# A change to a kernel

A Trainium2 kernel in raw Bass. Each change is traced through the code before it is run; then its result is given, and at the end why.

## The inputs

From the reference program:

~~~python
kernel_name = 'mk_decoder_postln_d2_seqx_r8_f33d34'
~~~

The reference program's inputs, by name, type and shape:

~~~text
x: float32 [128, 64, 128]
ctx_1024: float32 [128, 64, 128]
pos_BxS2: int32 [128, 64]
mask_Bx1xSxS2_ff1: float32 [128, 1, 64, 64]
L0_attn_input_norm_w: float32 [128]
L0_attn_ffn_norm_w: float32 [128]
L0_attn_in_proj_W: float32 [128, 512]
L0_attn_conv_W: float32 [4, 1, 256]
L0_attn_conv_b: float32 [256]
L0_attn_dt_W: float32 [256, 256]
L0_attn_dt_b: float32 [256]
L0_attn_B_W: float32 [256, 64]
L0_attn_C_W: float32 [256, 64]
L0_attn_A_log: float32 [64]
L0_attn_out_proj_W: float32 [256, 128]
L0_attn_gate_W: float32 [128, 256]
L0_attn_up_W: float32 [128, 256]
L0_attn_down_W: float32 [256, 128]
L0_xattn_w_q: float32 [128, 128]
L0_xattn_b_q: float32 [128]
L0_xattn_w_k: float32 [128, 128]
L0_xattn_b_k: float32 [128]
L0_xattn_w_v: float32 [128, 128]
L0_xattn_b_v: float32 [128]
L0_xattn_w_o: float32 [128, 128]
L0_xattn_b_o: float32 [128]
L0_ffn_norm1_w: float32 [128]
L0_ffn_norm2_w: float32 [128]
L0_ffn_wq: float32 [128, 128]
L0_ffn_wk: float32 [128, 128]
L0_ffn_wv: float32 [128, 128]
L0_ffn_wo: float32 [128, 128]
L0_ffn_router_w: float32 [128, 8]
L0_ffn_sh_gate: float32 [128, 256]
L0_ffn_sh_up: float32 [128, 256]
L0_ffn_sh_down: float32 [256, 128]
L0_ffn_e_gate: float32 [8, 128, 256]
L0_ffn_e_up: float32 [8, 128, 256]
L0_ffn_e_down: float32 [8, 256, 128]
L1_attn_Wq: float32 [128, 1024]
L1_attn_Wk: float32 [128, 256]
L1_attn_Wv: float32 [128, 256]
L1_attn_Wo: float32 [1024, 128]
L1_xattn_wq_w: float32 [128, 128]
L1_xattn_wq_b: float32 [128]
L1_xattn_wk_w: float32 [128, 128]
L1_xattn_wk_b: float32 [128]
L1_xattn_wv_w: float32 [128, 128]
L1_xattn_wv_b: float32 [128]
L1_xattn_wo_w: float32 [128, 128]
L1_xattn_wo_b: float32 [128]
L1_ffn_in_proj_w: float32 [4, 384, 128]
L1_ffn_in_proj_b: float32 [4, 384]
L1_ffn_out_proj_w: float32 [4, 128, 128]
L1_ffn_out_proj_b: float32 [4, 128]
L1_ffn_ln1_w: float32 [4, 128]
L1_ffn_ln1_b: float32 [4, 128]
L1_ffn_lin1_w: float32 [4, 512, 128]
L1_ffn_lin1_b: float32 [4, 512]
L1_ffn_lin2_w: float32 [4, 128, 512]
L1_ffn_lin2_b: float32 [4, 128]
L1_ffn_ln2_w: float32 [4, 128]
L1_ffn_ln2_b: float32 [4, 128]
L1_ffn_gate_w: float32 [4, 128]
L1_ffn_gate_b: float32 [4]
~~~

## The kernel

This version passes the check below. Parts that the changes do not touch are left out, as marked.

~~~python
from contextlib import ExitStack
import numpy as np
import concourse.bass as bass
from concourse import mybir
F32 = mybir.dt.float32
BF16 = mybir.dt.bfloat16
I32 = mybir.dt.int32
ACT = mybir.ActivationFunctionType
ALU = mybir.AluOpType
AX = mybir.AxisListType
B, S, D = 128, 64, 128
TILES = B * S // 128
H8 = 16
LN_EPS = 1e-5
class Signal:
    def __init__(self, sem, per, unit=1):
        self.sem, self.per, self.unit = sem, per, unit
    def at(self, i, k=None):
        v = i * (self.per * self.unit) + ((self.per if k is None else k) * self.unit + 1)
        return max(v, 1) if isinstance(v, int) else v
class SlotSignal:
    def __init__(self, sems, per):
        self.sems, self.per = sems, per
    def of(self, u):
        return self.sems[u]
    def at(self, i, u):
        v = (i - u) * (8 * self.per) + (16 * self.per + 1)
        return max(v, 1) if isinstance(v, int) else v
class Stage:
    def __init__(self, nc, sems, mem, name):
        self.nc, self.mem, self.name, self.handles = nc, mem, name, []
        mem.callback(self.end)
    def end(self):
        self.nc.clear_and_free_semaphores(self.handles)
        self.nc.all_engine_barrier()
    def sb(self, name, shape, dt=F32):
        return self.mem.enter_context(self.nc.sbuf_tensor(f"{self.name}_{name}", shape, dt))
    def semaphore(self, name):
        sem = self.nc.alloc_semaphore(name=f"{self.name}_{name}")
        self.handles.append(sem)
        self.nc.gpsimd.sem_inc(sem, 1)
        return sem
    def counter(self, name, per=1):
        return Signal(self.semaphore(name), per)
    def dma_signal(self, name, per=1):
        return Signal(self.semaphore(name), per, 16)
    def slot_signal(self, name, per=1):
        return SlotSignal([self.semaphore(f"{name}{u}") for u in range(2)], per)
def bcast_rows(row, n=128):
# ... lines 50 to 55 stand in the diff
def attention8(nc, sems, ps, name, x_in, x_out, w, ctx=None, pre_norm=False, qkv_bias=False, rope=None,
               causal=False, mask=None, tail="ln"):
    QUADS = TILES // 2
    SCALE = 8.0 ** -0.5
    has_ctx = ctx is not None
    with ExitStack() as mem:
        st = Stage(nc, sems, mem, name)
        ident = st.sb("ident", [128, 128])
        wq = st.sb("wq", [128, 128])
        wk = st.sb("wk", [128, 128])
        wv = st.sb("wv", [128, 128])
# ... lines 67 to 96 left out
        if pre_norm:
# ... lines 98 to 104 left out
            loads.append((norm_w[:], w["norm_w"]))
        if qkv_bias:
# ... lines 107 to 110 left out
            loads += [(bq[:], w["bq"]), (bk[:], w["bk"]), (bo[:], bcast_rows(w["bo"]))]
            loads += [(bv[:, b, :], bcast_rows(w["bv"])) for b in range(4)]
        if rope:
# ... lines 114 to 117 left out
            cs = st.sb("cs", [128, 2, 2, 256])
# ... lines 119 to 127 left out
        if mask is not None:
            mk = st.sb("mk", [128, 2, 2, 64])
            dead = st.sb("dead", [128, 2048])
        if tail == "affine":
            lnw = st.sb("lnw", [128, 128])
            lnb = st.sb("lnb", [128, 128])
            loads += [(lnw[:], bcast_rows(w["lnw"])), (lnb[:], bcast_rows(w["lnb"]))]
        w_loaded = st.dma_signal("w_loaded", len(loads))
# ... lines 136 to 165 left out
        pT_done = st.counter("pT_done", 2)
        pT_ready = st.counter("pT_ready", 2)
        o_done = st.counter("o_done", 2)
        oT_ready = st.counter("oT_ready")
        y_done = st.counter("y_done")
        biased = st.counter("biased")
        TAIL = {"none": 0, "ln": 6, "affine": 8}[tail]
        res_taken = st.counter("res_taken")
        tailed = st.counter("tailed", max(TAIL, 1))
        rstd_ready = st.counter("rstd_ready", 2)
        S_ps = ps[:, 0:4, :]
        P_g = p[:].rearrange("p u (g t h k) -> p u g t h k", g=4, t=2, h=4)
        Y_ps = ps[:, 5, 256:512]
        lead_ps = ps[:, 4, :]
        with nc.Block() as block:
            @block.sync
            def _(sp):
                for dst, src in loads:
                    sp.dma_start(dst, src).then_inc(w_loaded.sem, 16)
                def lead(i, u):
                    sp.wait_ge(xT_done.sem, xT_done.at(i - 2))
                    sp.dma_start(x[:, u], tiles_of(x_in, i, 2)).then_inc(x_loaded.of(u), 16)
                    if has_ctx:
                        sp.dma_start(c[:, u], tiles_of(ctx, i, 2)).then_inc(c_loaded.of(u), 16)
# ... lines 190 to 196 stand in the diff
                        sp.dma_start(mk[:, u], mask[bass.ds(2 * i, 2)].rearrange("t p k -> p t k")).then_inc(
                            mk_loaded.of(u), 16)
                def trail(i, u):
                    if qkv_bias:
                        sp.wait_ge(biased.sem, biased.at(i - 2))
                    sp.wait_ge(res_taken.sem, res_taken.at(i - 2))
                    sp.dma_start(xr[:, u], tiles_of(x_in, i, 2)).then_inc(xr_loaded.of(u), 16)
                def store(i, u):
                    if tail == "none":
                        sp.wait_ge(res_taken.sem, res_taken.at(i))
                    else:
# ... lines 208 to 217 left out
                with sp.Fori(1, (QUADS - 2) // 2) as r:
# ... lines 219 to 229 left out
            def _(pe):
# ... lines 231 to 246 left out
                def project_qk(i):
# ... lines 248 to 251 left out
                    if rope:
# ... lines 253 to 256 left out
                def project_v(i):
                    if rope:
# ... lines 259 to 265 left out
                def scores(i, u):
                    if mask is not None:
# ... lines 268 to 271 left out
                    if rope:
# ... lines 273 to 334 left out
                pe.wait_ge(w_loaded.sem, w_loaded.at(0))
# ... lines 336 to 340 left out
                with pe.Fori(0, (QUADS - 2) // 2) as r:
# ... lines 342 to 349 left out
            def _(act):
                def take_x(i):
# ... lines 352 to 356 left out
                    nc.scalar.activation(kvT[:], kv.rearrange("p (b a k) -> p b a k", b=4, a=1).to_broadcast([128, 4, 2, 64]),
                                         ACT.Identity, scale=norm_w[:, 0:1] if pre_norm else 1.0).then_inc(xT_ready.sem, 1)
                def take_qk(i, u):
                    if rope:
# ... lines 361 to 383 left out
                def quad(i, u, lead, trail):
# ... lines 385 to 388 left out
                    if mask is None:
# ... lines 390 to 396 left out
                    if mask is not None:
                        exponentials(i, u)
                act.wait_ge(w_loaded.sem, w_loaded.at(0))
# ... lines 400 to 402 left out
                with act.Fori(0, (QUADS - 2) // 2) as r:
# ... lines 404 to 410 left out
            def _(pool):
# ... lines 412 to 416 left out
                def mask_heads(i, u):
                    pool.wait_ge(s_done.sem, s_done.at(i - 2))
                    if rope:
# ... lines 420 to 422 left out
                    nc.gpsimd.tensor_tensor(
                        km[:, u], kT[:].rearrange("p (b a k) -> p b a k", b=4, a=1).to_broadcast([128, 4, 4, 64]),
                        head_mask[:].rearrange("p (a h c) -> p a h c", a=1, c=1).to_broadcast([128, 4, 4, 64]),
                        ALU.mult).then_inc(km_ready.sem, 1)
                def normalise(i, u):
                    pool.wait_ge(rec_ready.sem, rec_ready.at(i))
                    v = p[:, u].rearrange("p (c k) -> p c k", k=64)
                    nc.gpsimd.tensor_tensor(v, v, rec[:].rearrange("p (c a) -> p c a", a=1).to_broadcast([128, 32, 64]),
                                            ALU.mult).then_inc(p_ready.sem, 1)
                def add_bias(i, u):
                    pool.wait_ge(xr_loaded.of(u), xr_loaded.at(i, u))
                    nc.gpsimd.tensor_tensor(xr[:, u], xr[:, u],
                                            bo[:].rearrange("p (a d) -> p a d", a=1).to_broadcast([128, 2, 128]),
# ... lines 436 to 458 left out
                pool.wait_ge(w_loaded.sem, w_loaded.at(0))
# ... lines 460 to 467 left out
                with pool.Fori(1, (QUADS - 4) // 2) as r:
# ... lines 469 to 480 left out
            def _(dve):
                def set_constants():
                    nc.vector.memset(vbd[:], 0.0).then_inc(consts_set.sem, 1)
                    if causal:
                        dve.wait_ge(w_loaded.sem, w_loaded.at(0))
# ... lines 486 to 506 left out
                def times_cos(i, u):
# ... lines 508 to 510 left out
                    for z, b in enumerate((bq, bk)):
                        nc.vector.scalar_tensor_tensor(qc[:, z], lead_ps[:, 256 * z:256 * z + 256], b[:, 0:1], cs[:, u, 0],
                                                       ALU.add, ALU.mult).then_inc(qk_taken.sem, 1)
                def rotate(i, u):
                    dve.wait_ge(qs_done.sem, qs_done.at(i))
                    for z, b in enumerate((bqs, bks)):
                        nc.vector.scalar_tensor_tensor(qs[:, z], lead_ps[:, 256 * z:256 * z + 256], b[:, 0:1], cs[:, u, 1],
# ... lines 518 to 536 left out
                def softmax_shift(i, u):
# ... lines 538 to 541 left out
                    if mask is not None:
                        dve.wait_ge(mk_loaded.of(u), mk_loaded.at(i, u))
                        for t in range(2):
                            m = mk[:, u, t].rearrange("p (a c k) -> p a c k", a=1, c=1).to_broadcast([128, 4, 4, 64])
# ... lines 546 to 556 left out
                    nc.vector.tensor_tensor(dst, src, top[:].rearrange("p (c a) -> p c a", a=1).to_broadcast([128, 32, 64]),
                                            ALU.subtract).then_inc(shifted.sem, 1)
# ... lines 559 to 586 left out
                def scale(i, u):
                    dve.wait_ge(rstd_ready.sem, rstd_ready.at(i))
                    dve.wait_ge(y_stored.of(u), y_stored.at(i - 2, u))
                    for t in range(2):
                        nc.vector.tensor_scalar(y[:, u, t], res[:, t], mv[:, t, 0:1], rstd[:, t:t + 1],
                                                ALU.subtract, ALU.mult).then_inc(tailed.sem, 1)
                    if tail == "affine":
                        dve.wait_ge(tailed.sem, tailed.at(i, 6))
                        nc.vector.tensor_tensor(y[:, u], y[:, u], lnw[:].rearrange("p (a d) -> p a d", a=1).to_broadcast(
                            [128, 2, 128]), ALU.mult).then_inc(tailed.sem, 1)
                        dve.wait_ge(tailed.sem, tailed.at(i, 7))
                        nc.vector.tensor_tensor(y[:, u], y[:, u], lnb[:].rearrange("p (a d) -> p a d", a=1).to_broadcast(
                            [128, 2, 128]), ALU.add).then_inc(tailed.sem, 1)
                def quad(i, u, lead, end=True, ahead=True):
# ... lines 601 to 607 left out
                    if lead and rope:
                        times_cos(i + 1, 1 - u)
                    sums(i, u)
                    if lead and rope:
# ... lines 612 to 617 left out
                dve.wait_ge(w_loaded.sem, w_loaded.at(0))
                dve.wait_ge(consts_set.sem, consts_set.at(0))
                if rope:
# ... lines 621 to 628 left out
                with dve.Fori(1, (QUADS - 4) // 2) as r:
# ... lines 630 to 638 left out
def mamba(nc, sems, ps, dram, x_in, x_out):
    CHUNKS, N, G = TILES // 4, 64, 2
    GROUPS = N // G
# ... lines 642 to 644 left out
    with ExitStack() as mem:
        st = Stage(nc, sems, mem, "mb")
        ident = st.sb("ident", [128, 128])
        sel = st.sb("sel", [128, N], BF16)
        sel_f = st.sb("sel_f", [128, N])
# ... lines 650 to 656 left out
        a_neg = st.sb("a_neg", [128, N])
# ... lines 658 to 686 left out
        loads = [(ident[:], dram["ident"]), (sel_f[:], dram["mb_sel"]), (norm_w[:], dram["mb_norm_w"]),
                 (w_in[:], dram["mb_in"]), (conv_w[:], dram["mb_conv_w"]), (conv_b[:], dram["mb_conv_b"]),
                 (w_dt[:], dram["mb_dt"]), (dt_b[:], dram["mb_dt_b"]), (w_bc[:], dram["mb_bc"]),
                 (a_neg[:], bcast_rows(dram["mb_a_log"])), (w_out[:], dram["mb_out"])]
        K = 2 * GROUPS
        w_loaded = st.dma_signal("w_loaded", len(loads))
# ... lines 693 to 714 left out
        b_done = st.counter("b_done", N)
        b_taken = st.counter("b_taken", N)
# ... lines 717 to 721 left out
        summed = st.counter("summed", K)
        gated = st.counter("gated", 2)
        out_done = st.counter("out_done")
        y_ready = st.counter("y_ready")
        def bcast_sel(n):
            return sel[:, n:n + 1].to_broadcast([128, 128])
        def loop(eng, chunk, first, last):
            first()
            chunk(0, 0, True, False)
            with eng.Fori(0, (CHUNKS - 2) // 2) as r:
                for v in range(2):
                    chunk(2 * r + (1 + v), (1 + v) % 2, True, True)
            chunk(CHUNKS - 1, (CHUNKS - 1) % 2, False, True)
            last(CHUNKS - 1, (CHUNKS - 1) % 2)
        with nc.Block() as block:
            @block.sync
            def _(sp):
                for dst, src in loads:
                    sp.dma_start(dst, src).then_inc(w_loaded.sem, 16)
                def load(i, u):
                    sp.wait_ge(y_ready.sem, y_ready.at(i - 2))
                    sp.dma_start(x[:, u], tiles_of(x_in, i, 4)).then_inc(x_loaded.of(u), 16)
                def store(i, u):
                    sp.wait_ge(y_ready.sem, y_ready.at(i))
                    sp.dma_start(tiles_of(x_out, i, 4), y[:, u]).then_inc(y_stored.of(u), 16)
                load(0, 0)
                load(1, 1)
                with sp.Fori(0, CHUNKS // 2 - 1) as r:
# ... lines 750 to 757 left out
            def _(pe):
# ... lines 759 to 825 left out
                def first():
                    pe.wait_ge(w_loaded.sem, w_loaded.at(0))
# ... lines 828 to 862 left out
            def _(act):
# ... lines 864 to 917 left out
                def first():
                    act.wait_ge(w_loaded.sem, w_loaded.at(0))
# ... lines 920 to 952 left out
            def _(pool):
# ... lines 954 to 958 left out
                def take_rest(i, u):
# ... lines 960 to 963 left out
                    nc.gpsimd.tensor_tensor(rest[:], bc[0:64], bc_hi[0:64, u], ALU.subtract).then_inc(rest_ready.sem, 1)
                    pool.wait_ge(rest_ready.sem, rest_ready.at(i, 1))
                def take_mid(i, u):
                    pool.wait_ge(u_ready.sem, u_ready.at(i - 1, 2 * 23 + 1))
                    nc.gpsimd.tensor_tensor(bc_hi[64:128, u], bc[64:128], bc_hi[64:128, u], ALU.subtract).then_inc(
                        rest_ready.sem, 1)
                    pool.wait_ge(rest_ready.sem, rest_ready.at(i, 2))
                def take_lo(i, u):
                    pool.wait_ge(u_ready.sem, u_ready.at(i - 1, 2 * 27 + 1))
                    pool.wait_ge(mid_ready.sem, mid_ready.at(i))
                    nc.gpsimd.tensor_tensor(bc_lo[0:64, u], rest[:], mid[:], ALU.subtract).then_inc(lo_ready.sem, 1)
                    pool.wait_ge(lo_ready.sem, lo_ready.at(i))
                pieces = {4: lambda i, u: norm_scale(i), 20: take_rest, 22: take_mid, 26: take_lo}
                def inputs(i, u, q, f):
# ... lines 978 to 983 left out
                    nc.gpsimd.tensor_tensor(h[:, k % SLOTS], Bb[:, q % 2],
                                            w[:, u, f].rearrange("p (a t) -> p a t", a=1).to_broadcast([128, G, 512]),
# ... lines 986 to 1009 left out
            def _(dve):
# ... lines 1011 to 1039 left out
                def step(i, f, k, ins):
                    ins.then_inc(dt_step.sem, 1)
                    dve.wait_ge(dt_step.sem, dt_step.at(i, 10 * f + k))
                def make_dt(i, u, f):
# ... lines 1044 to 1050 left out
                    for n, c in enumerate(LOG1P[4::-1]):
# ... lines 1052 to 1081 left out
                def first():
                    dve.wait_ge(w_loaded.sem, w_loaded.at(0))
# ... lines 1084 to 1090 left out
                        scan(i, q, 0)
                        if q == 1 and trail:
                            gating(i - 1, 1 - u)
                        weigh(i, q, 0)
                        scan(i, q, 1)
                        if q == 2 and trail:
                            output(i - 1, 1 - u)
                        if lead and q in pieces:
                            pieces[q](i + 1, 1 - u)
                        weigh(i, q, 1)
                def last(i, u):
# ... lines 1102 to 1109 stand in the diff
    C3 = float(TWO_PI - C1 - C2)
    ROUND = 1.5 * 2.0 ** 23
    PI_IN = 3.1415925
    with ExitStack() as mem:
        st = Stage(nc, sems, mem, "rope")
# ... lines 1115 to 1195 stand in the diff
    CHUNKS = TILES // 4
    norm_eps = 1e-6 if moe else 1e-5
    with ExitStack() as mem:
        st = Stage(nc, sems, mem, name)
        ident = st.sb("ident", [128, 128])
        norm_w = st.sb("norm_w", [128, 1])
        wg = st.sb("wg", [128, E, 256])
        wu = st.sb("wu", [128, E, 256])
        wd = st.sb("wd", [128, E, 2, 128])
        x = st.sb("x", [128, 2, 4, 128])
        skip = st.sb("skip", [128, 2, 4, 128])
# ... lines 1207 to 1225 left out
        if moe:
            wr = st.sb("wr", [128, 8])
            order = st.sb("order", [128, 8])
            loads += [(wr[:], dram["router"]), (order[:], bcast_rows(dram["order"]))]
# ... lines 1230 to 1238 left out
        w_loaded = st.dma_signal("w_loaded", len(loads))
# ... lines 1240 to 1244 left out
        xT_done = st.counter("xT_done")
        hT_ready = st.counter("hT_ready")
        gu_done = st.counter("gu_done", 2 * E)
        gate_ready = st.counter("gate_ready", 2 * E)
        gu_ready = st.counter("gu_ready", 2 * E)
        down_done = st.counter("down_done", E)
        acc_set = st.counter("acc_set")
        added = st.counter("added", E)
        r_done = st.counter("r_done")
        r_step = st.counter("r_step", 24)
        r_exp = st.counter("r_exp", 2)
        tailed = st.counter("tailed", 2)
        y_ready = st.counter("y_ready")
        rstd_ready = st.counter("rstd_ready", 2)
        with nc.Block() as block:
            @block.sync
            def _(sp):
                for dst, src in loads:
                    sp.dma_start(dst, src).then_inc(w_loaded.sem, 16)
                def load(i, u):
                    sp.wait_ge(y_ready.sem, y_ready.at(i - 2))
                    sp.dma_start(x[:, u], tiles_of(x_in, i, 4)).then_inc(x_loaded.of(u), 16)
                    sp.dma_start(skip[:, u], tiles_of(x_skip, i, 4)).then_inc(x_loaded.of(u), 16)
                def store(i, u):
                    sp.wait_ge(y_ready.sem, y_ready.at(i))
                    sp.dma_start(tiles_of(x_out, i, 4), y[:, u]).then_inc(y_stored.of(u), 16)
                load(0, 0)
                load(1, 1)
                with sp.Fori(0, CHUNKS // 2 - 1) as r:
# ... lines 1274 to 1281 left out
            def _(pe):
# ... lines 1283 to 1328 left out
                pe.wait_ge(w_loaded.sem, w_loaded.at(0))
                turn(0)
                with pe.Fori(0, CHUNKS // 2 - 1) as r:
# ... lines 1332 to 1336 left out
            def _(act):
# ... lines 1338 to 1361 left out
                act.wait_ge(w_loaded.sem, w_loaded.at(0))
                take(0, 0)
                with act.Fori(0, CHUNKS // 2 - 1) as r:
# ... lines 1365 to 1369 left out
            def _(pool):
# ... lines 1371 to 1385 left out
                with pool.Fori(0, CHUNKS - 1) as i:
# ... lines 1387 to 1390 left out
            def _(dve):
# ... lines 1392 to 1437 left out
                def finish(i, u):
# ... lines 1439 to 1449 left out
                    for t in range(4):
                        ins = nc.vector.tensor_scalar(y[:, u, t], acc[:, t], ymv[:, t, 0:1], rstd[:, t:t + 1],
                                                      ALU.subtract, ALU.mult)
                    ins.then_inc(y_ready.sem, 1)
                def wide(v):
                    return v.rearrange("p (t a) -> p t a", a=1).to_broadcast([128, 4, 8])
                def step(i, k, ins):
                    ins.then_inc(r_step.sem, 1)
                    dve.wait_ge(r_step.sem, r_step.at(i, k))
                def pick(i, k, src, top, onehot):
                    step(i, k + 1, nc.vector.reduce_max(top[:], src[:], AX.X))
                    step(i, k + 2, nc.vector.tensor_tensor(cand[:], src[:], wide(top[:]), ALU.is_equal))
                    step(i, k + 3, nc.vector.tensor_tensor(
                        cand[:], cand[:], order[:].rearrange("p (a e) -> p a e", a=1).to_broadcast([128, 4, 8]), ALU.mult))
                    step(i, k + 4, nc.vector.reduce_max(r1[:], cand[:], AX.X))
                    step(i, k + 5, nc.vector.tensor_tensor(onehot[:], cand[:], wide(r1[:]), ALU.is_equal))
                def router(i):
# ... lines 1467 to 1469 left out
                    step(i, 2, nc.vector.tensor_tensor(lg[:], logits, wide(r1[:]), ALU.subtract))
# ... lines 1471 to 1477 left out
                    step(i, 17, nc.vector.tensor_tensor(m2[:], m2[:], m1[:], ALU.subtract))
# ... lines 1479 to 1499 left out
                dve.wait_ge(w_loaded.sem, w_loaded.at(0))
                pre(0, 0)
                with dve.Fori(0, CHUNKS // 2 - 1) as r:
# ... lines 1503 to 1506 left out
def gqa(nc, sems, ps, dram, x_in, x_out):
    QUADS = TILES // 2
# ... lines 1509 to 1511 left out
    with ExitStack() as mem:
        st = Stage(nc, sems, mem, "gq")
# ... lines 1514 to 1519 left out
        sin = st.sb("sin", [128, 64])
# ... lines 1521 to 1550 left out
        loads = [(ident[:], dram["ident"]), (wq[:], dram["g_wq"]), (wk[:], dram["g_wk"]), (wv[:], dram["g_wv"]),
                 (wo[:], dram["g_wo"]), (cos[:], dram["g_cos"]), (sin[:], dram["g_sin"]), (alibi[:], dram["g_alibi"])]
        w_loaded = st.dma_signal("w_loaded", len(loads))
# ... lines 1554 to 1564 left out
        s_done = st.counter("s_done")
        biased = st.counter("biased")
        top_ready = st.counter("top_ready")
        shifted = st.counter("shifted")
        exp_done = st.counter("exp_done")
        summed = st.counter("summed")
        rec_ready = st.counter("rec_ready")
        p_ready = st.counter("p_ready")
        tailed = st.counter("tailed", 6)
        rstd_ready = st.counter("rstd_ready", 2)
        lead_ps = ps[:, 4:6, :].rearrange("p a n -> p (a n)")
        trail_ps = ps[:, 6:8, :].rearrange("p a n -> p (a n)")
        S_ps = ps[:, 0:4, :].rearrange("p a n -> p (a n)")
        def cols(bank0, c, n):
            return slice(None), bank0 + c // 512, slice(c % 512, c % 512 + n)
        with nc.Block() as block:
            @block.sync
            def _(sp):
                for dst, src in loads:
                    sp.dma_start(dst, src).then_inc(w_loaded.sem, 16)
                def lead(i, u):
                    sp.wait_ge(lead_done.sem, lead_done.at(i - 2))
                    sp.dma_start(x[:, u], tiles_of(x_in, i, 2)).then_inc(x_loaded.of(u), 16)
                def trail(i, u):
                    sp.wait_ge(trail_taken.sem, trail_taken.at(i - 2))
                    sp.dma_start(xr[:, u], tiles_of(x_in, i, 2)).then_inc(xr_loaded.of(u), 16)
                def store(i, u):
                    sp.wait_ge(tailed.sem, tailed.at(i))
                    sp.dma_start(tiles_of(x_out, i, 2), y[:, u]).then_inc(y_stored.of(u), 16)
# ... lines 1594 to 1596 left out
                with sp.Fori(0, (QUADS - 2) // 2) as r:
# ... lines 1598 to 1608 left out
            def _(pe):
# ... lines 1610 to 1686 left out
                pe.wait_ge(w_loaded.sem, w_loaded.at(0))
# ... lines 1688 to 1690 left out
                with pe.Fori(0, (QUADS - 2) // 2) as r:
# ... lines 1692 to 1697 left out
            def _(act):
                def lead(i, u, step):
                    act.wait_ge(lead_done.sem, lead_done.at(i, step + 1))
                    if step == TURN_X:
                        nc.scalar.copy(xT1[:], ps[:, 4, 0:256])
                        ins = nc.scalar.activation(xT[:], ps[:, 4, 0:256].rearrange(
                            "p (b a k) -> p b a k", b=4, a=1).to_broadcast([128, 4, 2, 64]), ACT.Identity)
# ... lines 1705 to 1752 left out
                with act.Fori(0, (QUADS - 2) // 2) as r:
# ... lines 1754 to 1759 left out
            def _(pool):
# ... lines 1761 to 1763 left out
                def turn_k(i):
                    pool.wait_ge(lead_taken.sem, lead_taken.at(i, K + 1))
                    nc.gpsimd.tensor_tensor(
                        kr[:], kc[:].rearrange("p (c a d) -> p c a d", c=8, a=1).to_broadcast([128, 8, 2, 64]),
                        ks[:].rearrange("p (c a d) -> p c a d", c=8, a=1).to_broadcast([128, 8, 2, 64]),
                        ALU.add).then_inc(k_turned.sem, 1)
                def normalise(i, u):
                    pool.wait_ge(rec_ready.sem, rec_ready.at(i))
                    v = p[:, u].rearrange("p (c k) -> p c k", k=64)
                    nc.gpsimd.tensor_tensor(v, v, rec[:].rearrange("p (c a) -> p c a", a=1).to_broadcast([128, 32, 64]),
# ... lines 1774 to 1794 left out
                with pool.Fori(0, (QUADS - 2) // 2) as r:
# ... lines 1796 to 1800 left out
            def _(dve):
                def rotate(src, c, s, heads):
                    src = src.rearrange("p (h d) -> p h d", d=64)
                    cv, sv = c.rearrange("p (h d) -> p h d", d=64), s.rearrange("p (h d) -> p h d", d=64)
                    one = lambda a, n: a.rearrange("p (h d) -> p h d", h=1).to_broadcast([128, heads, n])
                    nc.vector.tensor_tensor(cv, src, one(cos[:], 64), ALU.mult)
                    nc.vector.tensor_tensor(sv[:, :, 0:32], src[:, :, 32:64], one(sin[:, 0:32], 32), ALU.mult)
                    return nc.vector.tensor_tensor(sv[:, :, 32:64], src[:, :, 0:32], one(sin[:, 32:64], 32), ALU.mult)
# ... lines 1809 to 1830 left out
                def softmax_shift(i, u):
                    dve.wait_ge(s_done.sem, s_done.at(i))
                    dve.wait_ge(trail_done.sem, trail_done.at(i - 2))
                    nc.vector.tensor_tensor(p[:, u].rearrange("p (t n) -> p t n", t=2), S_ps.rearrange(
                        "p (t n) -> p t n", t=2), alibi[:].rearrange("p (a n) -> p a n", a=1).to_broadcast(
# ... lines 1836 to 1840 left out
                    nc.vector.tensor_tensor(v, v, top[:].rearrange("p (c a) -> p c a", a=1).to_broadcast([128, 32, 64]),
                                            ALU.subtract).then_inc(shifted.sem, 1)
# ... lines 1843 to 1849 left out
                def finish(i, u):
# ... lines 1851 to 1864 left out
                    for t in range(2):
                        nc.vector.tensor_scalar(y[:, u, t], res[:, t], mv[:, t, 0:1], rstd[:, t:t + 1],
                                                ALU.subtract, ALU.mult).then_inc(tailed.sem, 1)
# ... lines 1868 to 1886 left out
                dve.wait_ge(w_loaded.sem, w_loaded.at(0))
# ... lines 1888 to 1890 left out
                with dve.Fori(0, (QUADS - 2) // 2) as r:
# ... lines 1892 to 1897 left out
def experts(nc, sems, ps, dram, x_in, t_in, x_out):
    E, F = 4, 4
    CHUNKS = TILES // 4
    with ExitStack() as mem:
        st = Stage(nc, sems, mem, "ex")
# ... lines 1903 to 1938 left out
        loads = [(ident[:], dram["ident"]), (average[:], dram["average"]), (w1[:], dram["ex_w1"]), (b1[:], dram["ex_b1"]),
                 (w2[:], dram["ex_w2"]), (b2[:], dram["ex_b2"]), (wg[:], dram["ex_wg"]), (bg[:], bcast_rows(dram["ex_bg"])),
                 (order[:], bcast_rows(dram["ex_order"])),
                 (lnw[:].rearrange("p e d -> p (e d)"), bcast_rows(dram["ex_lnw"])),
                 (lnb[:].rearrange("p e d -> p (e d)"), bcast_rows(dram["ex_lnb"]))]
        w_loaded = st.dma_signal("w_loaded", len(loads))
# ... lines 1945 to 1953 left out
        up_done = st.counter("up_done", E * F)
        up_taken = st.counter("up_taken", E * F)
        down_done = st.counter("down_done", E)
        down_taken = st.counter("down_taken", E)
        back_done = st.counter("back_done", E)
        res_taken = st.counter("res_taken", E)
        st_done = st.counter("st_done", E + 1)
        mv_ready = st.counter("mv_ready", E + 1)
        rstd_ready = st.counter("rstd_ready", 2 * (E + 1))
        scaled = st.counter("scaled", E + 1)
        weighted = st.counter("weighted", E)
        shifted = st.counter("shifted", E)
        added = st.counter("added", E)
        g_end = st.counter("g_end", 3)
        with nc.Block() as block:
            @block.sync
            def _(sp):
                for dst, src in loads:
                    sp.dma_start(dst, src).then_inc(w_loaded.sem, 16)
                def store(i, u):
                    sp.wait_ge(scaled.sem, scaled.at(i))
                    sp.dma_start(tiles_of(x_out, i, 4), y[:, u]).then_inc(y_stored.of(u), 16)
                def chunk(i, u, ahead):
                    if ahead:
                        sp.wait_ge(added.sem, added.at(i - 1))
                        sp.dma_start(x[:, 1 - u], tiles_of(x_in, i + 1, 4)).then_inc(x_loaded.of(1 - u), 16)
                    for e in range(E):
                        if e == 0:
# ... lines 1982 to 1987 left out
                with sp.Fori(0, CHUNKS // 2 - 1) as r:
# ... lines 1989 to 1995 left out
            def _(pe):
# ... lines 1997 to 2043 left out
                pe.wait_ge(w_loaded.sem, w_loaded.at(0))
                with pe.Fori(0, CHUNKS // 2) as r:
# ... lines 2046 to 2048 left out
            def _(act):
# ... lines 2050 to 2080 left out
                act.wait_ge(w_loaded.sem, w_loaded.at(0))
                with act.Fori(0, CHUNKS) as i:
                    chunk(i)
            @block.gpsimd
            def _(pool):
# ... lines 2086 to 2090 left out
                def affine(i, e):
                    pool.wait_ge(added.sem, added.at(i, e - 1) if e >= 1 else added.at(i - 1))
                    pool.wait_ge(scaled.sem, scaled.at(i, e + 1))
                    row = lambda w: w[:, e].rearrange("p (a d) -> p a d", a=1).to_broadcast([128, 4, 128])
# ... lines 2095 to 2100 left out
                pool.wait_ge(w_loaded.sem, w_loaded.at(0))
                with pool.Fori(0, CHUNKS) as i:
# ... lines 2103 to 2107 left out
            def _(dve):
                def wide(v):
                    return v.rearrange("p (t a) -> p t a", a=1).to_broadcast([128, 4, E])
                def row(v):
                    return v.rearrange("p (a e) -> p a e", a=1).to_broadcast([128, 4, E])
                def step(i, k, ins):
                    ins.then_inc(g_step.sem, 1)
                    dve.wait_ge(g_step.sem, g_step.at(i, k))
# ... lines 2116 to 2121 left out
                def gates(i):
# ... lines 2123 to 2127 left out
                    step(i, 3, nc.vector.tensor_tensor(lg[:], rest[:], wide(r1[:]), ALU.subtract))
# ... lines 2129 to 2151 left out
                def norm(i, e):
# ... lines 2153 to 2158 left out
                    for t in range(4):
                        ins = nc.vector.tensor_scalar(z[:, t], z[:, t], mv[:, t, 0:1], rstd[:, t:t + 1], ALU.subtract,
# ... lines 2161 to 2170 left out
                def chunk(i, u):
# ... lines 2172 to 2189 left out
                    for t in range(4):
                        ins = nc.vector.tensor_scalar(y[:, u, t], acc[:, t], mv[:, t, 0:1], rstd[:, t:t + 1],
                                                      ALU.subtract, ALU.mult)
                    ins.then_inc(scaled.sem, 1)
                dve.wait_ge(w_loaded.sem, w_loaded.at(0))
                with dve.Fori(0, CHUNKS // 2 - 1) as r:
# ... lines 2196 to 2199 left out
def more_layout(a, inp):
    f = np.float32
    part = np.arange(128)
    freq = (f(10000.0) ** (-(np.arange(4, dtype=f) * f(2.0)) / f(8))).astype(f)
    a["rope_freq"] = freq[(part % 8) // 2].reshape(128, 1)
    a["rope_sign"] = np.where(part % 2 == 0, f(-1), f(1)).reshape(128, 1)
    up = lambda w: w.transpose(1, 0, 2)
    down = lambda w: w.reshape(-1, 2, 128, D).transpose(2, 0, 1, 3)
    t = "L0_attn_"
    a["mb_sel"] = (part[:, None] % 64 == np.arange(64)[None, :]).astype(f)
    a["mb_norm_w"] = inp[t + "input_norm_w"].reshape(D, 1)
    a["mb_in"] = inp[t + "in_proj_W"].reshape(D, 4, 128)
# ... lines 2212 to 2214 left out
    twice = [np.tile(inp[t + z].reshape(2, 128, 64), (1, 1, 2)) for z in ("B_W", "C_W")]
    a["mb_bc"] = np.stack(twice, 2).transpose(1, 0, 2, 3)
    a["mb_a_log"] = inp[t + "A_log"]
    a["mb_out"] = inp[t + "out_proj_W"].reshape(2, 128, D).transpose(1, 0, 2)
    a["s0norm_w"] = inp[t + "ffn_norm_w"].reshape(D, 1)
    a["s0wg"], a["s0wu"], a["s0wd"] = up(inp[t + "gate_W"][None]), up(inp[t + "up_W"][None]), down(inp[t + "down_W"][None])
    t = "L0_ffn_"
    a["monorm_w"] = inp[t + "norm2_w"].reshape(D, 1)
    a["mowg"] = up(np.concatenate([inp[t + "sh_gate"][None], inp[t + "e_gate"]]))
    a["mowu"] = up(np.concatenate([inp[t + "sh_up"][None], inp[t + "e_up"]]))
    a["mowd"] = down(np.concatenate([inp[t + "sh_down"][None], inp[t + "e_down"]]))
    a["router"] = inp[t + "router_w"]
    a["order"] = np.arange(8, 0, -1).astype(f)
    t = "L1_attn_"
    a["g_wq"], a["g_wk"], a["g_wv"] = inp[t + "Wq"], inp[t + "Wk"], inp[t + "Wv"]
    a["g_wo"] = inp[t + "Wo"].reshape(8, 128, D).transpose(1, 0, 2)
    inv = f(1) / f(10000.0) ** (np.arange(0, 64, 2, dtype=f) / f(64))
    ang = (part % 64).astype(f)[:, None] * np.concatenate([inv, inv])[None, :]
    a["g_cos"] = np.cos(ang)
    a["g_sin"] = np.sin(ang) * np.where(np.arange(64) < 32, f(-1), f(1))
    t = "L1_ffn_"
    a["average"] = np.where(part[:, None] // 64 == part[None, :] // 64, f(1 / 64), f(0))
    a["ex_w1"] = inp[t + "lin1_w"].transpose(2, 0, 1)
    a["ex_b1"] = inp[t + "lin1_b"].reshape(4, 4, 128).transpose(2, 0, 1)
    a["ex_w2"] = inp[t + "lin2_w"].reshape(4, D, 4, 128).transpose(3, 0, 2, 1)
    a["ex_b2"] = inp[t + "lin2_b"].T
    a["ex_wg"], a["ex_bg"] = inp[t + "gate_w"].T, inp[t + "gate_b"]
    a["ex_order"] = np.arange(4, 0, -1).astype(f)
    a["ex_lnw"], a["ex_lnb"] = inp[t + "ln2_w"].reshape(-1), inp[t + "ln2_b"].reshape(-1)
    slopes = ((2.0 ** -0.5) ** (1 + np.arange(16))).astype(f)
    rel = (np.arange(64)[None, :] - (part % 64)[:, None]).astype(f)
    a["g_alibi"] = (f(8) * (slopes[None, :, None] * rel[:, None, :])).reshape(128, 1024)
def host_layout(inp):
    f = np.float32
    a = {}
    a["x"] = inp["x"].reshape(TILES, 128, D)
    a["ctx"] = inp["ctx_1024"].reshape(TILES, 128, D)
    a["pos"] = inp["pos_BxS2"].reshape(B * S)
    a["mask"] = inp["mask_Bx1xSxS2_ff1"].reshape(TILES, 128, S)
    part = np.arange(128)
    a["ident"] = np.eye(128, dtype=f)
    a["head_mask"] = ((part[:, None] // 8) % 4 == np.arange(4)[None, :]).astype(f)
    a["sel_q"] = (part[None, :] % 64 == np.arange(64)[:, None]).astype(f)
    a["future"] = np.where(np.arange(512)[None, :] % 64 > np.arange(64)[:, None], f(-1e30), f(0))
# ... lines 2259 to 2270 left out
    a["x0bqs"], a["x0bks"] = col(pair_swap(inp["L0_xattn_b_q"])), col(pair_swap(inp["L0_xattn_b_k"]))
    a["f0norm_w"] = col(inp["L0_ffn_norm1_w"])
    for e in range(4):
        w, b = inp["L1_ffn_in_proj_w"][e], inp["L1_ffn_in_proj_b"][e]
        for n, z in enumerate("qkv"):
            a[f"e{e}w{z}"] = w[n * D:(n + 1) * D].T
            a[f"e{e}b{z}"] = col(b[n * D:(n + 1) * D]) if z != "v" else b[n * D:(n + 1) * D]
        a[f"e{e}wo"] = inp["L1_ffn_out_proj_w"][e].T
        a[f"e{e}bo"] = inp["L1_ffn_out_proj_b"][e]
        a[f"e{e}lnw"], a[f"e{e}lnb"] = inp["L1_ffn_ln1_w"][e], inp["L1_ffn_ln1_b"][e]
    more_layout(a, inp)
    return {k: np.ascontiguousarray(v) for k, v in a.items()}
def stage_weights(dram, prefix, names):
    return {n: dram[prefix + n] for n in names} | {"ident": dram["ident"], "head_mask": dram["head_mask"]}
# ... lines 2285 to 2297 stand in the diff
                       rope=tables, causal=True)
        def attn_moe(src, dst):
            w = stage_weights(dram, "f0", wn + ["norm_w"]) | {"norm_eps": 1e-6}
            attention8(nc, sems, ps, "f0", src, dst, w, pre_norm=True, tail="none")
        def xattn1(src, dst):
            attention8(nc, sems, ps, "x1", src, dst, stage_weights(dram, "x1", wn + bn), ctx=dram["ctx"],
                       qkv_bias=True, mask=dram["mask"])
        def expert_attn(e, src, dst):
            attention8(nc, sems, ps, f"e{e}", src, dst, stage_weights(dram, f"e{e}", wn + bn + ["lnw", "lnb"]),
                       qkv_bias=True, tail="affine")
        if stages is None:
            mamba(nc, sems, ps, dram, x, h[0])
            swiglu(nc, sems, ps, "s0", dram, x, h[0], h[1])
            xattn0(h[1], h[2])
            attn_moe(h[2], h[3])
            swiglu(nc, sems, ps, "mo", dram, h[2], h[3], h[4])
            gqa(nc, sems, ps, dram, h[4], h[5])
            xattn1(h[5], h[6])
            for e in range(4):
                expert_attn(e, h[6], h[e])
            experts(nc, sems, ps, dram, h[6], h[0:4], out)
        else:
            g = dict(globals())
            stages(locals() | g)
def kernel(**inputs):
    import concourse.bacc as bacc
    from concourse.bass_utils import run_bass_kernel_spmd
    arrays = host_layout({k: np.asarray(v) for k, v in inputs.items()})
    nc = bacc.Bacc("TRN2", target_bir_lowering=False, num_devices=1)
    dram = {k: nc.dram_tensor("in_" + k, v.shape, mybir.dt.from_np(v.dtype), kind="ExternalInput").ap()
            for k, v in arrays.items()}
    out = nc.dram_tensor("out", (TILES, 128, D), F32, kind="ExternalOutput").ap()
    build(nc, dram, out)
    got = run_bass_kernel_spmd(nc, [{"in_" + k: v for k, v in arrays.items()}], core_ids=[0])
    return got.results[0]["out"].reshape(B, S, D)
~~~

## The check

Each version is built for the chip and then run in the instruction-level simulator with its race detector on. The run must end, and the outputs must be finite and agree with the reference within bounds. A version can fail by a data race, a semaphore race, a deadlock, NaN or inf, wrong values, a read of memory that it has not written, or a refusal by the build. The simulator fills memory that was never written with NaN and refuses most reads of bytes that still belong to an earlier tile. The race detector takes semaphore waits and drains, with what follows from them, as order. Queue order serves between TensorE's matmuls and transposes, except in the row-tile case below; on another engine it does not order a compute instruction's write after an earlier compute instruction's read, whatever the distance. It also counts as data races, when nothing orders them, two engines on one PSUM bank and 32-partition quadrant, reads included; two matmuls from different row tiles of one tiling mode into one bank and quadrant; and two Pool instructions in which different Q7 cores both read or both write the same 16 partitions, the cores being counted from each operand's start partition. A wait on an engine's compute instruction covers its earlier compute instructions. Most reads of SBUF or PSUM bytes last written under another tensor's name are refused, padding included.

## Change 1, to the kernel above

~~~diff
--- before.py
+++ after.py
@@ -50,6 +50,8 @@
     return row.rearrange("(a n) -> a n", a=1).to_broadcast([n, row.shape[0]])
 def tiles_of(dram, i, n):
     return dram[bass.ds(i * n, n)].rearrange("t p d -> p t d")
+def every_head(v):
+    return bass.AP(v.tensor, v.offset, [[0, H8]] + list(v.ap))
 def diagonal(v, h2):
     (row, rows), (block, blocks), _ = v.ap
     return bass.AP(v.tensor, v.offset + 8 * h2, [[row, rows], [block, blocks], [48, 2], [1, 8]])
@@ -190,7 +192,7 @@
                     if rope:
                         sp.wait_ge(rot_ready.sem, rot_ready.at(i - 2))
                         for z in range(2):
-                            sp.dma_start(cs[:, u, z], rope[z][bass.ds(i, 1)].rearrange("a p t -> p (a t)")).then_inc(
+                            sp.dma_start(cs[:, u, z], every_head(rope[z][:, bass.ds(256 * i, 256)])).then_inc(
                                 cs_loaded.of(u), 16)
                     if mask is not None:
                         sp.wait_ge(masked.sem, masked.at(i - 2))
@@ -1102,8 +1104,9 @@
                     gating(i, u)
                     output(i, u)
                 loop(dve, chunk, first, last)
-def rope_tables(nc, sems, dram, cos_out, sin_out):
-    N = 1024
+def rope_tables(nc, sems, dram, tables):
+    PARTS = 128 // 8
+    N = B * S // PARTS
     TWO_PI = 2 * np.pi
     C1 = 6.28125
     C2 = float(np.float32(np.floor((TWO_PI - C1) * 2.0 ** 21) / 2.0 ** 21))
@@ -1115,81 +1118,57 @@
         freq = st.sb("freq", [128, 1])
         sign = st.sb("sign", [128, 1])
         pos_i = st.sb("pos_i", [128, N], I32)
-        pos_f = st.sb("pos_f", [128, N])
         angle = st.sb("angle", [128, N])
-        count = st.sb("count", [128, N])
-        turned = st.sb("turned", [128, N])
-        sin = st.sb("sin", [128, N])
-        w_loaded = st.dma_signal("w_loaded", 2)
-        pos_loaded = st.dma_signal("pos_loaded")
+        count = st.sb("count", [128, 2, N])
+        turned = st.sb("turned", [128, 2, N])
+        loaded = st.dma_signal("loaded", 2 + PARTS)
         cast = st.counter("cast", 2)
         reduced = st.counter("reduced", 14)
         sine = st.counter("sine", 2)
         signed = st.counter("signed")
-        stored = st.dma_signal("stored", 2)
+        stored = st.dma_signal("stored", 2 * PARTS)
         with nc.Block() as block:
             @block.sync
             def _(sp):
-                sp.dma_start(freq[:], dram["rope_freq"]).then_inc(w_loaded.sem, 16)
-                sp.dma_start(sign[:], dram["rope_sign"]).then_inc(w_loaded.sem, 16)
-                for i in range(B * S // N):
-                    sp.wait_ge(cast.sem, cast.at(i - 1))
-                    sp.dma_start(pos_i[:], dram["pos"][bass.ds(i * N, N)].rearrange("(a n) -> a n", a=1).to_broadcast(
-                        [128, N])).then_inc(pos_loaded.sem, 16)
-                    sp.wait_ge(signed.sem, signed.at(i))
-                    sp.dma_start(sin_out[bass.ds(4 * i, 4)].rearrange("a p t -> p a t"),
-                                 sin[:].rearrange("p (a t) -> p a t", a=4)).then_inc(stored.sem, 16)
-                    sp.wait_ge(sine.sem, sine.at(i))
-                    sp.dma_start(cos_out[bass.ds(4 * i, 4)].rearrange("a p t -> p a t"),
-                                 turned[:].rearrange("p (a t) -> p a t", a=4)).then_inc(stored.sem, 16)
-                    sp.wait_ge(stored.sem, stored.at(i))
+                sp.dma_start(freq[:], dram["rope_freq"]).then_inc(loaded.sem, 16)
+                sp.dma_start(sign[:], dram["rope_sign"]).then_inc(loaded.sem, 16)
+                for c in range(PARTS):
+                    sp.dma_start(pos_i[8 * c:8 * c + 8, :], bcast_rows(dram["pos"][N * c:N * c + N], 8)).then_inc(
+                        loaded.sem, 16)
+                for z, ready in enumerate((sine, signed)):
+                    sp.wait_ge(ready.sem, ready.at(0, 1))
+                    for c in range(PARTS):
+                        sp.dma_start(tables[z][:, N * c:N * c + N], turned[8 * c:8 * c + 8, z]).then_inc(stored.sem, 16)
+                sp.wait_ge(stored.sem, stored.at(0))
             @block.vector
             def _(dve):
-                dve.wait_ge(w_loaded.sem, w_loaded.at(0))
-                with dve.Fori(0, B * S // N) as i:
-                    dve.wait_ge(pos_loaded.sem, pos_loaded.at(i))
-                    nc.vector.tensor_copy(pos_f[:], pos_i[:]).then_inc(cast.sem, 1)
-                    dve.wait_ge(cast.sem, cast.at(i, 1))
-                    nc.vector.tensor_scalar(angle[:], pos_f[:], freq[:, 0:1], None, ALU.mult).then_inc(cast.sem, 1)
-                    dve.wait_ge(cast.sem, cast.at(i, 2))
-                    for n, shift in enumerate((0.0, 0.25)):
-                        k = 7 * n
-                        if n == 1:
-                            dve.wait_ge(sine.sem, sine.at(i, 1))
-                        nc.vector.tensor_scalar(count[:], angle[:], 1.0 / TWO_PI, shift, ALU.mult, ALU.add).then_inc(
-                            reduced.sem, 1)
-                        dve.wait_ge(reduced.sem, reduced.at(i, k + 1))
-                        nc.vector.tensor_scalar(count[:], count[:], ROUND, None, ALU.add).then_inc(reduced.sem, 1)
-                        dve.wait_ge(reduced.sem, reduced.at(i, k + 2))
-                        nc.vector.tensor_scalar(count[:], count[:], ROUND, None, ALU.subtract).then_inc(reduced.sem, 1)
-                        dve.wait_ge(reduced.sem, reduced.at(i, k + 3))
-                        dve.wait_ge(stored.sem, stored.at(i - 1))
-                        nc.vector.scalar_tensor_tensor(turned[:], count[:], -C1, angle[:], ALU.mult, ALU.add).then_inc(
-                            reduced.sem, 1)
-                        dve.wait_ge(reduced.sem, reduced.at(i, k + 4))
-                        nc.vector.scalar_tensor_tensor(turned[:], count[:], -C2, turned[:], ALU.mult, ALU.add).then_inc(
-                            reduced.sem, 1)
-                        dve.wait_ge(reduced.sem, reduced.at(i, k + 5))
-                        nc.vector.scalar_tensor_tensor(turned[:], count[:], -C3, turned[:], ALU.mult, ALU.add).then_inc(
-                            reduced.sem, 1)
-                        dve.wait_ge(reduced.sem, reduced.at(i, k + 6))
-                        if n == 0:
-                            nc.vector.tensor_scalar(turned[:], turned[:], PI_IN, -PI_IN, ALU.min, ALU.max).then_inc(
-                                reduced.sem, 1)
-                        else:
-                            nc.vector.tensor_scalar(turned[:], turned[:], np.pi / 2, PI_IN, ALU.add, ALU.min).then_inc(
-                                reduced.sem, 1)
-                        if n == 0:
-                            dve.wait_ge(sine.sem, sine.at(i, 1))
-                            nc.vector.tensor_scalar(sin[:], sin[:], sign[:, 0:1], None, ALU.mult).then_inc(signed.sem, 1)
+                dve.wait_ge(loaded.sem, loaded.at(0))
+                nc.vector.tensor_copy(angle[:], pos_i[:]).then_inc(cast.sem, 1)
+                dve.wait_ge(cast.sem, cast.at(0, 1))
+                nc.vector.tensor_scalar(angle[:], angle[:], freq[:, 0:1], None, ALU.mult).then_inc(cast.sem, 1)
+                dve.wait_ge(cast.sem, cast.at(0, 2))
+                for z, shift in enumerate((0.25, 0.0)):
+                    k, n, v = 7 * z, count[:, z], turned[:, z]
+                    steps = [lambda: nc.vector.tensor_scalar(n, angle[:], 1.0 / TWO_PI, shift, ALU.mult, ALU.add),
+                             lambda: nc.vector.tensor_scalar(n, n, ROUND, None, ALU.add),
+                             lambda: nc.vector.tensor_scalar(n, n, ROUND, None, ALU.subtract),
+                             lambda: nc.vector.scalar_tensor_tensor(v, n, -C1, angle[:], ALU.mult, ALU.add),
+                             lambda: nc.vector.scalar_tensor_tensor(v, n, -C2, v, ALU.mult, ALU.add),
+                             lambda: nc.vector.scalar_tensor_tensor(v, n, -C3, v, ALU.mult, ALU.add)]
+                    if z == 0:
+                        steps.append(lambda: nc.vector.tensor_scalar(v, v, np.pi / 2, PI_IN, ALU.add, ALU.min))
+                    else:
+                        steps.append(lambda: nc.vector.tensor_scalar(v, v, PI_IN, -PI_IN, ALU.min, ALU.max))
+                    for m, step in enumerate(steps):
+                        step().then_inc(reduced.sem, 1)
+                        dve.wait_ge(reduced.sem, reduced.at(0, k + m + 1))
+                dve.wait_ge(sine.sem, sine.at(0))
+                nc.vector.tensor_scalar(turned[:, 1], turned[:, 1], sign[:, 0:1], None, ALU.mult).then_inc(signed.sem, 1)
             @block.scalar
             def _(act):
-                with act.Fori(0, B * S // N) as i:
-                    act.wait_ge(reduced.sem, reduced.at(i, 7))
-                    act.wait_ge(stored.sem, stored.at(i - 1))
-                    nc.scalar.activation(sin[:], turned[:], ACT.Sin).then_inc(sine.sem, 1)
-                    act.wait_ge(reduced.sem, reduced.at(i, 14))
-                    nc.scalar.activation(turned[:], turned[:], ACT.Sin).then_inc(sine.sem, 1)
+                for z in range(2):
+                    act.wait_ge(reduced.sem, reduced.at(0, 7 * z + 7))
+                    nc.scalar.activation(turned[:, z], turned[:, z], ACT.Sin).then_inc(sine.sem, 1)
 def swiglu(nc, sems, ps, name, dram, x_skip, x_in, x_out):
     moe = name == "mo"
     E = 9 if moe else 1
@@ -2285,13 +2264,13 @@
 def build(nc, dram, out, stages=None, x_test=None):
     with ExitStack() as sems:
         ps = sems.enter_context(nc.psum_tensor("ps", [128, 8, 512], F32))
-        h = [nc.dram_tensor(f"hidden{n}", (TILES, 128, D), F32, kind="Internal").ap() for n in range(12)]
+        h = [nc.dram_tensor(f"hidden{n}", (TILES, 128, D), F32, kind="Internal").ap() for n in range(7)]
         wn = ["wq", "wk", "wv", "wo"]
         bn = ["bq", "bk", "bv", "bo"]
         x = dram["x"]
         def xattn0(src, dst):
-            tables = [t.rearrange("a p d -> (a p d)").rearrange("(i p t) -> i p t", p=128, t=256) for t in (h[9], h[10])]
-            rope_tables(nc, sems, dram, *tables)
+            tables = [nc.dram_tensor(f"rope{z}", (8, B * S), F32, kind="Internal").ap() for z in range(2)]
+            rope_tables(nc, sems, dram, tables)
             w = stage_weights(dram, "x0", wn + bn + ["wqs", "wks", "bqs", "bks"])
             w |= {"sel_q": dram["sel_q"], "future": dram["future"]}
             attention8(nc, sems, ps, "x0", src, dst, w, ctx=dram["ctx"], qkv_bias=True,
~~~

### Trace

1. Hunks in order.
 - New `every_head(v)`: builds an AP with a leading dim `[0, H8]`, H8 = 16.
 - `lead` in attention8: the source of the `cs[:, u, z]` DMA changes from `rope[z][bass.ds(i, 1)]` to `every_head(rope[z][:, bass.ds(256 * i, 256)])`; it still increments `cs_loaded.of(u)` by 16.
 - `rope_tables` signature takes `tables`; N goes from 1024 to `B * S // PARTS`.
 - Buffers: `pos_f` and `sin` go, `angle` stays [128, N], and `count` and `turned` become [128, 2, N]. `w_loaded` and `pos_loaded` merge into `loaded` (per 18); `stored` becomes per 32.
 - The sync, vector and scalar bodies lose their loops.
 - `build`: the `h` list shrinks from 12 to 7, and there are new DRAM tensors `rope0` and `rope1`, (8, 8192) each.

2. Sizes. TILES = 128*64/128 = 64, B*S = 8192, PARTS = 16 and N = 512. Per partition, `pos_i` is 2 KiB, `angle` 2 KiB, `count` 4 KiB and `turned` 4 KiB. The old version had six 4 KiB buffers, so space shrinks. No PSUM is touched.

3. Loads. For c = 0, partitions 0..7 receive `pos[0:512]`; for c = 7, partitions 56..63 receive `pos[3584:4096]`; for c = 15, partitions 120..127 receive `pos[7680:8192]`. `bcast_rows(..., 8)` gives `to_broadcast([8, 512])`, matching `pos_i[8*c:8*c+8, :]`, int32 on both sides, so no cast occurs in an SP-issued DMA. All 128 partitions are covered. A DMA may start at any partition multiple of 8: the quadrant starts in the Trainium skill's TensorE page concern matmul operands, not DMA.

4. Is the load wait complete? `Stage.semaphore` leaves each semaphore at 1. `loaded.at(0)` = 18*16 + 1 = 289, and the increments are 2 + 16 = 18 DMAs of 16, so 1 + 288 = 289. The Trainium skill's DMA page warns that a shared semaphore with DMAs in flight cannot identify one of them at an intermediate value. Here only the full total is awaited, so every byte of `freq`, `sign` and `pos_i` has landed. ACT reads none of them directly.

5. DVE chain. The `tensor_copy` into `angle` reads int32 and writes fp32; `cast` goes to 2, and `cast.at(0, 1)` = 2. The in-place multiply by `freq[:, 0:1]` takes `cast` to 3, and `cast.at(0, 2)` = 3. Both same-engine read-after-write pairs have waits, as the VectorE page requires. Replacing `pos_f` by `angle` is an element-for-element in-place operation of the same layout and leaves the arithmetic alone.

6. `reduced`, z = 0: k = 0, m = 0..6, waits `at(0, 1)`..`at(0, 7)` = 2..8, each after its own increment. z = 1: k = 7, waits 9..15. Seven steps each make 14, equal to `per`. Could the lambdas see the wrong `n`, `v` or `shift`? They are called inside the same z iteration, before those names are rebound. `for m, step in enumerate(steps)` rebinds neither `n` nor `v`.

7. Values. z = 0 has shift 0.25 and ends with `np.pi / 2, PI_IN, ALU.add, ALU.min`, which is the old n = 1 cosine branch. z = 1 has shift 0.0 and the symmetric clamp, which is the old sine branch. The C1, C2, C3 order is kept. Thus `turned[:, 0]` becomes cosine and `turned[:, 1]` sine.

8. ACT. z = 0 waits `reduced` >= 8, meaning the seventh DVE step of cosine has finished; it rewrites `turned[:, 0]` in place. DVE then works on `count[:, 1]` and `turned[:, 1]` and only reads `angle`. Do the bytes overlap? `turned[:, 0]` is bytes 0..2047 and `turned[:, 1]` is 2048..4095 of the tensor's row, so they are disjoint. z = 1 waits `reduced` >= 15, after the seventh DVE step of sine.

9. Sign. DVE waits `sine.at(0)` = 2 + 1 = 3, so both activations are done, then multiplies `turned[:, 1]` by `sign[:, 0:1]`; `signed` reaches 2. All inputs are in SBUF starting at partition 0, so no quadrant mismatch arises.

10. Stores. `enumerate((sine, signed))`: z = 0 waits `sine.at(0, 1)` = 2, first met by the cosine activation, the sole first incrementer. z = 1 waits `signed.at(0, 1)` = 2. Each z issues 16 DMAs, `turned[8c:8c+8, z]` [8, 512] into `tables[z][:, 512c:512c+512]` [8, 512]. After the cosine store nothing writes `turned[:, 0]`. `stored.at(0)` = 32*16 + 1 = 513 = 1 + 32*16. That wait comes before the block closes and `Stage.end` clears, so no increment is outstanding. The first read in the x0 stage follows it. The removed `stored.at(i - 1)` waits guarded buffer reuse, which no longer happens.

11. Meaning of a table row. Partition p = 8c + d carries `freq[(p % 8)//2]` and the sign by p % 2. Both depend only on d, so row d of the table is frequency and sign d for all 8192 tokens. The old `cs` partition p held the p % 8 pattern with tokens 256i..256i+255.

12. `every_head`. `rope[z][:, ds(256*i, 256)]` has ap [[8192, 8], [1, 256]] and offset 256i. The result is [[0, 16], [8192, 8], [1, 256]]. Flattened, row 8h + d reads table row d, exactly partition 8h + d of `cs`. At i = 0 the columns are 0..255, at i = 16 they are 4096..4351, and at i = 31 they are 7936..8191; the last element is 7*8192 + 8191 = 65535, inside 65536. A repeated source is allowed by the DMA page.

13. Is the DMA legal with source shape [16, 8, 256] and destination [128, 256]? Element counts agree: 32768 each. The destination steps partitions only in dim 0. The engine count takes the largest k <= 16 dividing 16 and 128, namely 16, and descriptors are 1 KiB runs, 8 rows per engine. The DMA page's rule takes each side's slowest dim separately, so unequal ranks are not forbidden by hardware. Whether the builder insists on equal shapes is not shown; this remains a residual risk toward a refusal. A second residual is the runtime `i` in `v.offset`; the printed constructor passes `v.offset` and `v.ap` on, as `diagonal` does, so the register part travels if it sits in either.

14. `cs` reuse. The `rot_ready.at(i - 2)` wait and two increments per slot are unchanged, so the `cs_loaded` count holds.

15. `h` with 7 entries: the printed uses are h[0]..h[6] and `h[0:4]`; h[9] and h[10] are gone. `rope0` and `rope1` are distinct from the `hidden{n}` and `in_` names, and every byte of each is written: 8 rows by 16*512 columns.

16. Weighing. All new counts balance, the table mapping is exact, and in-place uses are ordered. The riskiest new access is the `every_head` source against a [128, 256] destination; its order and bounds close with `[[0, H8]] + list(v.ap)`, leaving only a possible builder objection to the shape. The forecast is a pass, with a refusal as the main alternative.

Verdict before the run: it passes the check (chance of passing: 82 in 100).

### Result

The version failed with a semaphore race.

~~~text
SemaphoreRace: Activation (I-9152) increments semaphore 103:rope_sine from 2 to 3 and is not ordered after SP (I-9076)'s wait for it >= 2, which can be met by Pool (I-9051) (incremented it to 1) and also by this update: on hardware the wait may pass after either.
~~~

## Trying a fix

The message names three instructions on `rope_sine`: Pool's I-9051, the initial increment to 1 in `Stage.semaphore`; SP's I-9076, the `sine.at(0, 1)` wait for 2; and Activation's I-9152, which raises 2 to 3, the second sine activation. SP needs Pool's 1 plus the cosine increment. Step 10 took the cosine as sole first incrementer, yet between the two activations ACT waits only on `reduced`, and DVE waits on `sine` only after both. The change removed the old DVE wait on `sine.at(i, 1)` before the second chain. Queue order alone does not order the second increment after the first or after SP's wait. A repair must order it after the first; an ACT wait for `sine.at(0, z)` does so and leaves the DVE chains independent.

~~~diff
--- before.py
+++ after.py
@@ -1169,4 +1169,5 @@
                 for z in range(2):
                     act.wait_ge(reduced.sem, reduced.at(0, 7 * z + 7))
+                    act.wait_ge(sine.sem, sine.at(0, z))
                     nc.scalar.activation(turned[:, z], turned[:, z], ACT.Sin).then_inc(sine.sem, 1)
 def swiglu(nc, sems, ps, name, dram, x_skip, x_in, x_out):
~~~

For z = 0 the new wait asks for 1, which Pool supplies; for z = 1 it asks for 2, which the cosine activation supplies. The second increment thus follows both increments that SP counted, so SP's wait is unambiguous. No count or buffer changes, and neither wait depends on a later instruction, so no deadlock arises. `signed`, `reduced`, `loaded` and `stored` show no like slip. The remaining risk is a fault hidden in the later `cs` loads. Chance of passing: 90 in 100.

The patched version passed the check.

The check passed, so the race on `sine` is cured; the patched version was not run on a chip. The try's "Queue order alone does not order the second increment after the first" is false: ScalarE is strict FIFO, and Pool's increment was the loose one. Its "A repair must order it after the first" is false too: what was missing is order after Pool's increment, or after SP's wait. By the code either new wait would do alone, though neither was tested alone. The second makes the sine activation wait for the cosine one.

## Why change 1 failed

The rule comes from the message: an update that the wait did not count must not be able to help meet it. Such an update is safe when it is ordered after the wait, or after the increments that the wait counted.

Here the update that SP's wait did not count is the sine activation's, and the counted increment that it is not ordered after is the initialising one. `self.nc.gpsimd.sem_inc(sem, 1)` sets the base, and nothing printed orders it before the block. ACT's waits on `reduced` do not cover it, since the `reduced` counter is created earlier. If it comes late, the two activations alone can meet SP's partial wait.

The wait on `sine.at(0, 0)` can be met before the first activation by Pool alone. The wait on `sine.at(0, 1)` needs Pool and the cosine.

A chip would likely not be harmed (not run). Any two of the three increments include an ACT one, and the Trainium skill's PSUM page calls the ScalarE queue strict FIFO, so the cosine half is finished. By this reasoning the patch supplies the order that the check asks for, and the stored values would be the same without it.

The trace in hindsight. Step 10 went wrong: "`sine.at(0, 1)` = 2, first met by the cosine activation, the sole first incrementer". It took the base of 1 from step 4 ("leaves each semaphore at 1") as already in place. The `Stage` code shows a Pool increment with no barrier after it; the only printed barrier is in `end`, before the next stage's counters exist. Counting three increments against a wait for 2 would have shown a second pair that meets it.

In the passing kernel SP waited `sine.at(i)`, which is 3 at i = 0 and needs all three. The partial wait `sine.at(i, 1)` stood in DVE ahead of the steps that ACT's second activation waits for through `reduced.at(i, 14)`, so that increment was ordered after it. Step 10 examined the removed `stored` waits but not these.

Step 16's "All new counts balance" is true but does not settle ordering. The refusal feared in step 13 for the `every_head` DMA did not come: the patched version passed with that DMA unchanged.

To carry over. When a change adds or moves a partial-count wait, list every increment of that semaphore, its initialising one included, and check that each one that the wait does not count is ordered after the wait, or after all the increments that the wait counts.
